# A change to a kernel

A Trainium2 kernel in raw Bass. Each change is traced through the code before it is run; then its result is given, and at the end why.

## The inputs

The reference program's inputs, by name, type and shape:

~~~text
r_x: float32 [1024, 2048]
ids: int32 [1024, 4]
tbl_0: float32 [1000, 4]
tbl_1: float32 [1000000, 4]
tbl_2: float32 [1000, 4]
tbl_3: float32 [1000000, 4]
W_top1: float32 [2560, 512]
b_top1: float32 [512]
W_top2: float32 [512, 256]
b_top2: float32 [256]
W_top3: float32 [256, 1]
L0_rec_er_W1: float32 [2048, 2048]
L0_rec_er_b1: float32 [2048]
L0_rec_er_g1: float32 [2048]
L0_rec_er_be1: float32 [2048]
L0_rec_er_W2: float32 [2048, 2048]
L0_rec_er_b2: float32 [2048]
L0_rec_ei_W1: float32 [2048, 2048]
L0_rec_ei_b1: float32 [2048]
L0_rec_ei_g1: float32 [2048]
L0_rec_ei_be1: float32 [2048]
L0_rec_ei_W2: float32 [2048, 2048]
L0_rec_ei_b2: float32 [2048]
L0_rec_Wq_r: float32 [512, 512]
L0_rec_bq_r: float32 [512]
L0_rec_Wq_i: float32 [512, 512]
L0_rec_bq_i: float32 [512]
L0_rec_Wk_r: float32 [512, 512]
L0_rec_bk_r: float32 [512]
L0_rec_Wk_i: float32 [512, 512]
L0_rec_bk_i: float32 [512]
L0_rec_Wv_r: float32 [512, 512]
L0_rec_bv_r: float32 [512]
L0_rec_Wv_i: float32 [512, 512]
L0_rec_bv_i: float32 [512]
L0_rec_Wo_r: float32 [512, 512]
L0_rec_bo_r: float32 [512]
L0_rec_Wo_i: float32 [512, 512]
L0_rec_bo_i: float32 [512]
L0_rec_int_Wr: float32 [4, 512, 512]
L0_rec_int_Wi: float32 [4, 512, 512]
L0_rec_meas_Mr: float32 [512, 512]
L0_rec_meas_Mi: float32 [512, 512]
L0_rec_post_W: float32 [512, 512]
L0_rec_post_b: float32 [512]
L0_rec_post_g: float32 [512]
L0_rec_post_be: float32 [512]
~~~

## The kernel

This version passes the check below. Parts that the changes do not touch are left out, as marked.

~~~python
from contextlib import ExitStack
import concourse.bass as bass
from concourse import mybir
F32 = mybir.dt.float32
F32R = mybir.dt.float32r
BF16 = mybir.dt.bfloat16
I32 = mybir.dt.int32
U32 = mybir.dt.uint32
ACT = mybir.ActivationFunctionType
ALU = mybir.AluOpType
AX_X = mybir.AxisListType.X
P = 128
B = 1024
IN = 2048
D = 512
NT = 4
H = 8
HD = D // H
BANK = 512
KT = IN // P
DK = D // P
GROUP = 4
CB = 128
CHUNKS = B // CB
TOK = CB * NT
# ... lines 26 to 30 left out
    def sb(self, name, shape, dt=F32):
        return self.ctx.enter_context(self.nc.sbuf_tensor(self.prefix + name, shape, dt))
    def psum(self, name, shape):
        return self.ctx.enter_context(self.nc.psum_tensor(self.prefix + name, shape, F32))
    def sem(self, name):
        return self.ctx.enter_context(self.nc.semaphore(self.prefix + name))
def encoders(nc, io, scratch, keep):
# ... lines 38 to 42 left out
    with ExitStack() as ctx:
# ... lines 44 to 75 left out
        stored = m.sem("stored")
# ... lines 77 to 86 left out
        pre = scratch["pre"]
# ... lines 88 to 106 left out
        def _(pool):
# ... lines 108 to 125 left out
            def store(g):
                for b in range(8):
                    pool.wait_ge(bank_free, 8 * g + 8 + b + 1)
                    pool.dma_start(pre[g, b // 2, :, (b % 2) * HALF:(b % 2 + 1) * HALF],
                                   out_stage[:, b, :]).then_inc(stored, 16)
# ... lines 131 to 136 left out
            pool.wait_ge(stored, 16 * 8 * W1_GROUPS)
# ... lines 138 to 144 left out
            pool.wait_ge(stored, 16 * 8 * GROUPS)
            pool.wait_ge(gathered, 16 * NT * CHUNKS)
        @block.scalar
        def _(act):
            act.sem_inc(bank_free, 8)
            act.wait_ge(consts_in, 48)
            def split_w(g, k):
                act.wait_ge(w_in[k % RING], 16 * (4 * g + k // RING + 1))
                act.activation(w_hi[:, k % RING, :], w_stage[:, k % RING, :],
                               ACT.Identity).then_inc(w_hi_done, 1)
# ... lines 155 to 157 left out
            def split_src(s, k):
                act.activation(src_hi[:, k, :], src_stage[:, k % SLOTS, :], ACT.Identity).then_inc(src_hi_done, 1)
            def evacuate(g, with_stats):
                act.activation(group_bias[:, :], bias[:, bass.ds(g * GROUP, GROUP)], ACT.Copy).then_inc(bias_set, 1)
                act.wait_ge(bias_set, g + 1)
                for b in range(8):
                    act.wait_ge(bank_ready, 8 * g + b + 1)
                    if with_stats:
                        if not isinstance(g, int) or b >= 2:
                            act.wait_ge(summed, 16 * g + 2 * b - 3)
                        act.activation(square[:, b % 2, :], acc[:, b, :], ACT.Square,
                                       bias=group_bias[:, b // 2:b // 2 + 1]).then_inc(squared, 1)
                    if not isinstance(g, int) or g > 0:
                        act.wait_ge(stored, 128 * g)
                    act.activation(out_stage[:, b, :], acc[:, b, :], ACT.Identity,
                                   bias=group_bias[:, b // 2:b // 2 + 1]).then_inc(bank_free, 1)
            def make_h(e, k):
                act.wait_ge(norm_done, KT * e + k + 1)
                act.activation(src_stage[:, k % SLOTS, :], src_stage[:, k % SLOTS, :], ACT.Gelu,
                               scale=ln_g[:, e * KT + k:e * KT + k + 1],
# ... lines 178 to 194 left out
            evacuate(0, True)
            with act.Fori(1, W1_GROUPS) as g:
# ... lines 197 to 200 left out
                evacuate(g, True)
# ... lines 202 to 205 left out
            for e in range(2):
# ... lines 207 to 215 left out
                evacuate(g, False)
                make_h(e, KT - 2)
                make_h(e, KT - 1)
                with act.Fori(g + 1, g + 4) as g:
# ... lines 220 to 223 left out
                    evacuate(g, False)
            for k in range(EARLY, KT):
                split_w_later(GROUPS - 1, k)
            evacuate(GROUPS - 1, False)
        @block.vector
        def _(dve):
            def split_w(g, k):
                dve.wait_ge(w_hi_done, 16 * g + k + 1)
                dve.tensor_tensor(w_lo[:, k % RING, :], w_stage[:, k % RING, :],
                                  w_hi[:, k % RING, :].bitcast(F32), ALU.subtract).then_inc(w_ready, 1)
            def split_src(s, k):
                dve.wait_ge(src_hi_done, KT * s + k + 1)
                dve.tensor_tensor(src_lo[:, k, :], src_stage[:, k % SLOTS, :], src_hi[:, k, :].bitcast(F32),
                                  ALU.subtract).then_inc(src_ready, 1)
            def add_stats(g, e):
                for b in range(8):
                    half = slice((b % 2) * HALF, (b % 2 + 1) * HALF)
                    dve.wait_ge(squared, 8 * g + b + 1)
                    if not isinstance(g, int) or b >= 2:
# ... lines 243 to 246 left out
                    if not isinstance(g, int) or b >= 2:
# ... lines 248 to 250 left out
            def normalise(e, k):
                dve.wait_ge(src_in[k % SLOTS], 16 * (KT // SLOTS * (e + 1) + k // SLOTS + 1))
                dve.tensor_tensor(src_stage[:, k % SLOTS, :], src_stage[:, k % SLOTS, :], stats[:, e, 0, :],
                                  ALU.subtract).then_inc(centred, 1)
# ... lines 255 to 272 left out
            for e in range(2):
# ... lines 274 to 280 left out
                dve.tensor_tensor(stats[:, e, 1, :], both(1), src_stage[:, e, :],
                                  ALU.subtract).then_inc(stats_dve, 1)
# ... lines 283 to 314 left out
        def _(pe):
            def gemm(g, source):
                for k in range(KT):
                    if not isinstance(g, int):
# ... lines 319 to 356 left out
def attention(nc, io, scratch, keep):
# ... lines 358 to 362 left out
    with ExitStack() as ctx:
        m = Mem(nc, ctx, "att_")
        stage = m.sb("stage", [P, 4, D])
# ... lines 366 to 379 left out
        out_st = m.sb("out_st", [P, 2, H, P])
# ... lines 381 to 385 left out
        tile_in = [m.sem(f"tile_in{i}") for i in range(4)]
        hi_done = m.sem("hi_done")
# ... lines 388 to 400 left out
        mixed = m.sem("mixed")
        mixed_out = m.sem("mixed_out")
        stored = [m.sem(f"stored{i}") for i in range(2)]
# ... lines 404 to 407 left out
        s_src = scratch["pre"]
        out = scratch["mixed"]
        def w_place(t):
            return t + DK if t < DK else t + 2 * DK
        def s_place(c, t):
            if isinstance(c, int) and c == 0:
                return t if t < DK else t + DK
            return None
        def first(c):
            return isinstance(c, int) and c == 0
# ... lines 418 to 422 left out
        def _(sp):
            sp.sem_inc(stored[0], 16)
            sp.sem_inc(stored[1], 16)
            sp.dma_start(qk_bias[:, :, :], io["b_qk"]).then_inc(w_bias_in, 16)
            sp.dma_start(v_bias[:, :], io["b_v"]).then_inc(w_bias_in, 16)
            def load_w(t):
                sp.wait_ge(split_done, w_place(t) - 3)
                sp.dma_start(stage[:, t % 4, :], io["w_qkv"][t]).then_inc(tile_in[t % 4], 16)
            def load(c, tiles):
                for t in tiles:
# ... lines 433 to 437 left out
                    src = s_src[9 + 4 * e:13 + 4 * e, kt, :, bass.ds(c * CB, CB)].rearrange("n p b -> p n b")
                    sp.dma_start(stage[:, t % 4, :].rearrange("p (n b) -> p n b", n=NT),
                                 src).then_inc(tile_in[t % 4], 16)
            def store(c, blk):
                sp.wait_ge(mixed_out, BLK * c + blk + 1)
                sp.dma_start(out[c, blk], out_st[:, blk % 2, :, :]).then_inc(stored[blk % 2], 16)
# ... lines 444 to 457 left out
            for i in range(2):
                sp.wait_ge(stored[i], 16 * (1 + CHUNKS * BLK // 2))
# ... lines 460 to 463 left out
        def _(act):
            act.sem_inc(bank_free[QI], 1)
            act.sem_inc(bank_free[KI], 1)
            act.wait_ge(w_bias_in, 32)
            act.activation(neg_bias[:, :], qk_bias[:, KI, :], ACT.Identity, scale=-1.0).then_inc(neg_set, 1)
            def split_w(t):
                act.wait_ge(tile_in[t % 4], 16 * (w_place(t) // 4 + 1))
                act.activation(w_hi[:, t // DK, t % DK, :], stage[:, t % 4, :], ACT.Identity).then_inc(hi_done, 1)
            def split_s(c, t):
                if s_place(c, t) is None:
                    act.wait_ge(tile_in[t % 4], 16 * (W_TILES // 4 + 2 * c + t // 4 + 1))
                else:
                    act.wait_ge(tile_in[t % 4], 16 * (s_place(c, t) // 4 + 1))
                act.activation(tokens(s_hi[:, t // DK, t % DK, :]), in_tokens(stage[:, t % 4, :]),
                               ACT.Identity).then_inc(hi_done, 1)
            def evacuate(c, mt):
                act.wait_ge(gemm_ready, 24 * c + 4 * mt + QI + 1)
                if not first(c) or mt >= 2:
                    act.wait_ge(scores_done, 4 * c + mt - 1)
                slot = mt % 2
                for h in range(2):
                    rows = slice(h * HD, (h + 1) * HD)
                    last = act.activation(q[HD:P, slot, h, :], ps[rows, QI, :], ACT.Identity,
                                          bias=qk_bias[rows, QI, mt:mt + 1])
                last.then_inc(bank_free[QI], 1)
                act.wait_ge(gemm_ready, 24 * c + 4 * mt + KI + 1)
                for h in range(2):
                    rows = slice(h * HD, (h + 1) * HD)
                    act.activation(kk[HD:P, slot, h, 0, :], ps[rows, KI, :], ACT.Identity,
                                   bias=qk_bias[rows, KI, mt:mt + 1])
                for h in range(2):
                    rows = slice(h * HD, (h + 1) * HD)
                    last = act.activation(kk[0:HD, slot, h, 1, :], ps[rows, KI, :], ACT.Identity, scale=-1.0,
                                          bias=neg_bias[rows, mt:mt + 1])
                last.then_inc(bank_free[KI], 1)
# ... lines 499 to 508 left out
            def chunk(c, last_chunk):
                evacuate(c, 0)
# ... lines 511 to 513 left out
                for mt in range(1, 4):
                    evacuate(c, mt)
# ... lines 516 to 523 left out
                act.activation(prob[:, :, :, :], prob[:, :, :, :], ACT.Exp, scale=HD ** -0.5).then_inc(exp_done, 1)
# ... lines 525 to 547 left out
        def _(dve):
            dve.sem_inc(bank_free[QR], 1)
            dve.sem_inc(bank_free[KR], 1)
# ... lines 551 to 553 left out
            def split_w(t):
                dve.wait_ge(hi_done, w_place(t) + 1)
                dve.tensor_tensor(w_lo[:, t // DK, t % DK, :], stage[:, t % 4, :],
                                  w_hi[:, t // DK, t % DK, :].bitcast(F32), ALU.subtract).then_inc(split_done, 1)
            def split_s(c, t):
                if s_place(c, t) is None:
                    dve.wait_ge(hi_done, W_TILES + 8 * c + t + 1)
                else:
                    dve.wait_ge(hi_done, s_place(c, t) + 1)
                dve.tensor_tensor(tokens(s_lo[:, t // DK, t % DK, :]), in_tokens(stage[:, t % 4, :]),
                                  tokens(s_hi[:, t // DK, t % DK, :].bitcast(F32)), ALU.subtract).then_inc(split_done, 1)
            def evacuate(c, mt):
                dve.wait_ge(gemm_ready, 24 * c + 4 * mt + QR + 1)
                if not first(c) or mt >= 2:
                    dve.wait_ge(scores_done, 4 * c + mt - 1)
                slot = mt % 2
                for h in range(2):
                    rows = slice(h * HD, (h + 1) * HD)
                    last = dve.tensor_scalar(q[0:HD, slot, h, :], ps[rows, QR, :], qk_bias[rows, QR, mt:mt + 1],
                                             None, ALU.add)
                last.then_inc(bank_free[QR], 1)
                dve.wait_ge(gemm_ready, 24 * c + 4 * mt + KR + 1)
                for h in range(2):
                    rows = slice(h * HD, (h + 1) * HD)
                    dve.tensor_scalar(kk[0:HD, slot, h, 0, :], ps[rows, KR, :], qk_bias[rows, KR, mt:mt + 1],
                                      None, ALU.add)
                for h in range(2):
                    rows = slice(h * HD, (h + 1) * HD)
                    last = dve.tensor_scalar(kk[HD:P, slot, h, 1, :], ps[rows, KR, :], qk_bias[rows, KR, mt:mt + 1],
                                             None, ALU.add)
                last.then_inc(bank_free[KR], 1)
# ... lines 585 to 595 left out
            def out_blk(c, blk):
                dve.wait_ge(mixed, BLK * c + blk + 1)
                dve.wait_ge(stored[blk % 2], 16 * (2 * c + blk // 2 + 1))
                pair = 4 + 2 * (blk % 2)
                dve.tensor_tensor(out_st[:, blk % 2, :, :],
                                  ps[:, pair:pair + 2, :].rearrange("p a (h n) -> p (a h) n", n=P),
                                  v_bias[:, :].unsqueeze(2).broadcast_to([P, H, P]), ALU.add).then_inc(mixed_out, 1)
            def chunk(c, last_chunk):
# ... lines 604 to 606 left out
                evacuate(c, 0)
# ... lines 608 to 610 left out
                for mt in range(1, 4):
                    evacuate(c, mt)
# ... lines 613 to 619 left out
                dve.tensor_tensor(flat, flat, wide_peak, ALU.subtract).then_inc(shifted, 1)
# ... lines 621 to 632 left out
                if not first(c):
                    dve.wait_ge(mixed, BLK * c)
# ... lines 635 to 658 left out
        def _(pe):
# ... lines 660 to 704 left out
            def mix(c, blk):
# ... lines 706 to 716 left out
                last.then_inc(mixed, 1)
# ... lines 718 to 725 left out
                for blk in range(BLK):
                    mix(c, blk)
            chunk(0)
            with pe.Fori(1, CHUNKS) as c:
                chunk(c)
def out_proj(nc, io, scratch, keep, int_w):
    AHEAD = 6
    QB = 32 // NT
    with ExitStack() as ctx:
        m = Mem(nc, ctx, "out_")
        stage = m.sb("stage", [P, 2, DK, TOK])
        w_hi = m.sb("w_hi", [P, 2, DK, D], F32R)
        w_lo = m.sb("w_lo", [P, 2, DK, D], F32R)
# ... lines 739 to 744 stand in the diff
        bias_in = m.sem("bias_in")
        tile_in = [m.sem(f"tile_in{i}") for i in range(2)]
        w_in = [m.sem(f"w_in{i}") for i in range(2)]
        hi_done = m.sem("hi_done")
        split_done = m.sem("split_done")
        ready = m.sem("ready")
        free = m.sem("free")
        stored = [m.sem(f"stored{i}") for i in range(2)]
        int_in = [m.sem(f"int_in{i}") for i in range(2)]
# ... lines 754 to 760 stand in the diff
        @block.sync
        def _(sp):
            sp.dma_start(bias[:, :, :], io["b_o"]).then_inc(bias_in, 16)
            def load(c):
                for r in range(2):
                    if isinstance(c, int) and c == 0:
                        sp.dma_start(w_stage(r), io["w_o"][r]).then_inc(w_in[r], 16)
                    else:
                        sp.wait_ge(split_done, 2 * c + r + 1)
                    for odd in range(2):
                        for blk in range(NT):
# ... lines 772 to 783 stand in the diff
                    sp.wait_ge(int_split, 2 * c + i + 1)
                    sp.dma_start(int_stage[:, i, :, :], io["w_int"][2 * c + i]).then_inc(int_in[i], 16)
                load(c + 1)
                store(c)
            for c in range(AHEAD, CHUNKS - 1):
                load(c + 1)
# ... lines 790 to 805 stand in the diff
                                   ps[:, 4 * r + mt, :].rearrange("p (g n b) -> p n g b", n=NT, b=QB),
                                   ACT.Identity, bias=bias[:, r, mt:mt + 1]).then_inc(free, 1)
            for r in range(2):
                act.wait_ge(w_in[r], 16)
# ... lines 810 to 820 stand in the diff
                dve.wait_ge(hi_done, place(c, r))
                dve.tensor_tensor(x_lo[:, r, :, :], stage[:, r, :, :], x_hi[:, r, :, :].bitcast(F32),
                                  ALU.subtract).then_inc(split_done, 1)
            def split_int(c, i):
                tile = (slice(None), bass.ds(2 * c + i, 1), slice(None), slice(None))
                staged = int_stage[:, i:i + 1, :, :]
                dve.wait_ge(int_in[i], 16 * c + 16)
                dve.tensor_scalar(int_w["hi"][tile], staged, 1.0, None, ALU.mult).then_inc(int_hi, 1)
                dve.wait_ge(int_hi, 2 * c + i + 1)
                dve.tensor_tensor(int_w["lo"][tile], staged, int_w["hi"][tile].bitcast(F32),
                                  ALU.subtract).then_inc(int_split, 1)
            dve.sem_inc(int_split, 2)
            for r in range(2):
                dve.wait_ge(hi_done, place(0, r) - 1)
                dve.tensor_tensor(w_lo[:, r, :, :], w_stage(r), w_hi[:, r, :, :].bitcast(F32),
                                  ALU.subtract).then_inc(split_done, 1)
# ... lines 837 to 849 stand in the diff
                for r in range(2):
                    pe.wait_ge(split_done, place(c, r))
                    for mt in range(DK):
                        pe.wait_ge(free, 8 * c + 4 * r + mt + 1)
                        for kt in range(DK):
                            hi = w_hi[:, r, kt, mt * P:(mt + 1) * P]
                            lo = w_lo[:, r, kt, mt * P:(mt + 1) * P]
                            pe.matmul(ps[:, 4 * r + mt, :], hi, x_hi[:, r, kt, :], start=kt == 0, stop=False)
                            pe.matmul(ps[:, 4 * r + mt, :], hi, x_lo[:, r, kt, :], start=False, stop=False)
                            last = pe.matmul(ps[:, 4 * r + mt, :], lo, x_hi[:, r, kt, :], start=False,
                                             stop=kt == DK - 1)
                        last.then_inc(ready, 1)
            chunk(0)
            with pe.Fori(1, CHUNKS) as c:
                chunk(c)
def interference(nc, io, scratch, keep, int_w):
    RE, IM, NEG = range(3)
# ... lines 867 to 869 left out
    TILES = NT * CHUNKS
    TINY = 1e-36
    ZERO_SQ = 1.0201e-36
    with ExitStack() as ctx:
        m = Mem(nc, ctx, "int_")
        stage = m.sb("stage", [P, 2, 2, D])
        a_hi = m.sb("a_hi", [P, 2, 3, D], F32R)
        a_lo = m.sb("a_lo", [P, 2, 3, D], F32R)
# ... lines 878 to 884 left out
        sup = m.sb("sup", [P, 2, D])
# ... lines 886 to 893 left out
        HALF, HC = B // 2, CHUNKS // 2
        M_TILES = DK // 2
        as_tiles = lambda t: t.rearrange("p a b n -> p (a b) n")
        x_of = lambda part, comp: as_tiles(int_w[part][:, 2 * comp:2 * comp + 2, :, :])
        m_of = lambda part, t: int_w[part][:, 6 + t, :, :]
# ... lines 899 to 901 left out
        tile_in = [m.sem(f"tile_in{i}") for i in range(2)]
        hi_done = m.sem("hi_done")
        w_split = m.sem("w_split")
        a_split = m.sem("a_split")
        neg_done = m.sem("neg_done")
        ready = m.sem("ready")
        free = m.sem("free")
# ... lines 909 to 926 left out
        norm_step = m.sem("norm_step")
        norm_root = m.sem("norm_root")
        sup_scaled = m.sem("sup_scaled")
        stored = m.sem("stored")
        half_in = m.sem("half_in")
        meas_hi = m.sem("meas_hi")
        meas_split = m.sem("meas_split")
        turned = m.sem("turned")
        x_hi_done = m.sem("x_hi_done")
        x_split = m.sem("x_split")
        x_neg = m.sem("x_neg")
        measured = m.sem("measured")
        meas_sq = m.sem("meas_sq")
# ... lines 940 to 946 stand in the diff
        def before(p):
            new = sum(first for q in range(p) for _, _, first in terms(q))
            return new, 2 * p - new
        TERMS = before(N_PAIRS)[1]
        BEGUN = (2, 2, 3, 4)
        def ahead(c, i):
            return (c + 1, i + 1) if i < 3 else (c + 2, 0)
        def first(c):
            return isinstance(c, int) and c == 0
        def exists(c, i):
            return not isinstance(c, int) or NT * (c + 1) + i + 1 < TILES
        def staged(c, n):
            early = isinstance(c, int) and NT * c + n < 2
            return NT * c + n + 1 + (0 if early else W_LOADS)
        @block.sync
# ... lines 962 to 975 stand in the diff
            load(0, 0)
# ... lines 977 to 983 stand in the diff
            for n in (2, 3):
# ... lines 985 to 991 stand in the diff
                    if i == 1 and not first(c):
                        store(c - 1)
# ... lines 994 to 1000 stand in the diff
                chunk(c)
            chunk(CHUNKS - 2)
            load_meas(0)
            load_meas(1)
            sp.wait_ge(ready, TILES)
            sp.wait_ge(stored, 16 * (HC + 1))
            for c in range(HC):
                sp.dma_start(half_sup[:, c, :, :], dst[c]).then_inc(half_in, 16)
            load_meas(2)
            load_meas(3)
            store(CHUNKS - 2)
            store(CHUNKS - 1)
            for mt in range(DK):
                sp.wait_ge(amp_sq, mt + 1)
                sp.dma_start(scratch["amp"][mt], amp[:, mt, :]).then_inc(amp_stored, 16)
            sp.wait_ge(stored, 16 * (CHUNKS + 1))
            sp.wait_ge(amp_stored, 16 * DK)
        @block.gpsimd
        def _(pool):
            nc.gpsimd.memset(quarter[:, :], 0.25).then_inc(quarter_set, 1)
            pool.wait_ge(quarter_set, 1)
            nc.gpsimd.memset(quarter[:, ::NT + 1], 1.0).then_inc(quarter_set, 1)
            pool.wait_ge(quarter_set, 2)
            nc.gpsimd.tensor_tensor(strength[:, :].rearrange("p (c x) -> p c x", c=CHUNKS),
                                    strength[:, :].rearrange("p (c x) -> p c x", c=CHUNKS),
                                    quarter[:, :].unsqueeze(1).broadcast_to([P, CHUNKS, NT * NT]),
                                    ALU.mult).then_inc(quarter_set, 1)
        @block.scalar
        def _(act):
            act.sem_inc(free, NT)
            def split_hi(c, n):
                early = isinstance(c, int) and NT * c + n < 2
# ... lines 1033 to 1042 stand in the diff
                act.wait_ge(ready, NT * c + n + 1)
                act.wait_ge(spent, NT * c + n + 1)
                act.activation(unit[:, :, n, :], ps[:, 2 * n:2 * n + 2, :], ACT.Square).then_inc(squares, 1)
                act.activation(z[:, :, n, :], ps[:, 2 * n:2 * n + 2, :], ACT.Copy).then_inc(free, 1)
            def inverse(c, n):
                act.wait_ge(sq_sum, NT * c + n + 1)
                act.activation(unit[:, 0, n, :], w[:, n, :], ACT.Abs_reciprocal_sqrt).then_inc(rough, 1)
                act.wait_ge(rough, NT * c + n + 1)
                act.activation(unit[:, 1, n, :], unit[:, 0, n, :], ACT.Square).then_inc(rough_sq, 1)
            def begin_weights(c, p):
                act.wait_ge(cosine, N_PAIRS * c + p + 1)
                for a, b, is_first in terms(p):
                    if is_first:
                        act.activation(w[:, b, :], f[:, p % 2, :], ACT.Identity, scale=s_now[:, a, b:b + 1],
                                       bias=s_now[:, b, b:b + 1]).then_inc(begun, 1)
            def norm_squares(c):
                act.wait_ge(spent, NT * c + 2 * NT)
                act.activation(unit[:, :, NT - 1, :], sup[:, :, :], ACT.Square,
# ... lines 1061 to 1064 left out
            def scale_sup(c):
                act.wait_ge(norm_step, 3 * c + 3)
                act.activation(sup[:, :, :], sup[:, :, :], ACT.Identity, scale=norm[:, 3:4]).then_inc(sup_scaled, 1)
            def split_meas(t):
                act.wait_ge(tile_in[t % 2], 16 * ((TILES + W_LOADS) // 2 + t // 2 + 1))
                act.wait_ge(ready, TILES)
                act.activation(m_of("hi", t), stage[:, t % 2, :, :], ACT.Identity).then_inc(meas_hi, 1)
            def x_part(part):
                act.wait_ge(turned, part + 1)
                act.activation(x_of("hi", part), ps[:, 4 * part:4 * part + 4, :], ACT.Identity).then_inc(x_hi_done, 1)
            def negate():
                act.wait_ge(x_hi_done, 2)
                act.activation(x_of("hi", NEG), x_of("hi", IM).bitcast(F32), ACT.Identity,
                               scale=-1.0).then_inc(x_hi_done, 1)
                act.wait_ge(x_split, 2)
                act.activation(x_of("lo", NEG), x_of("lo", IM).bitcast(F32), ACT.Identity,
                               scale=-1.0).then_inc(x_neg, 1)
# ... lines 1082 to 1088 left out
            def chunk(c):
                last = isinstance(c, int) and c == CHUNKS - 1
# ... lines 1091 to 1103 left out
                if last:
                    x_part(IM)
# ... lines 1106 to 1134 left out
            for t in range(W_LOADS):
                act.wait_ge(tile_in[t % 2], 16 * (t // 2 + 2))
                act.activation(w3_hi[:, t, :, :], stage[:, t % 2, :, :], ACT.Identity).then_inc(hi_done, 1)
# ... lines 1138 to 1150 left out
            x_part(RE)
# ... lines 1152 to 1160 left out
        def _(dve):
            dve.sem_inc(spent, NT)
# ... lines 1163 to 1165 left out
                                         op0=ALU.add, op1=ALU.add).then_inc(sq_sum, 1)
            def unit_vector(c, n):
                tile = NT * c + n
                dve.wait_ge(sq_sum, tile + 1)
                dve.tensor_scalar(is_zero[:, n, :], w[:, n, :], ZERO_SQ, 4.0, ALU.is_le,
                                  ALU.mult).then_inc(flagged, 1)
                dve.wait_ge(rough_sq, tile + 1)
                dve.tensor_tensor(w[:, n, :], w[:, n, :], unit[:, 1, n, :], ALU.mult).then_inc(refined, 1)
                dve.wait_ge(refined, 2 * tile + 1)
                dve.scalar_tensor_tensor(out=w[:, n, :], in0=w[:, n, :], scalar=3.0, in1=unit[:, 0, n, :],
                                         op0=ALU.subtract, op1=ALU.mult).then_inc(refined, 1)
                dve.wait_ge(refined, 2 * tile + 2)
                dve.wait_ge(free, tile + NT + 1)
                dve.tensor_tensor(unit[:, :, n, :], z[:, :, n, :],
# ... lines 1180 to 1187 stand in the diff
                                  ALU.subtract).then_inc(meas_split, 1)
            def pair(c, p):
                i, j = PAIRS[p]
                done = N_PAIRS * c + p + 1
                dve.wait_ge(units, NT * c + j + 1)
                if p:
                    dve.wait_ge(cosine, done - 1)
                dve.tensor_tensor(prod[:, :, :], unit[:, :, i, :], unit[:, :, j, :], ALU.mult).then_inc(multiplied, 1)
                dve.wait_ge(flagged, NT * c + j + 1)
                dve.tensor_tensor(either[:, :], is_zero[:, i, :], is_zero[:, j, :], ALU.add).then_inc(either_set, 1)
                dve.wait_ge(multiplied, done)
                if p >= 2:
                    dve.wait_ge(begun, NT * c + before(p - 1)[0])
                dve.tensor_tensor(f[:, p % 2, :], prod[:, 0, :], prod[:, 1, :], ALU.add).then_inc(dotted, 1)
# ... lines 1202 to 1215 left out
            def apply(c, n, terms_done):
                dve.wait_ge(weighted, TERMS * c + terms_done)
                out = z[:, :, n, :]
                if n == 0:
                    dve.wait_ge(stored, 16 * c + 16)
                    out = sup[:, :, :]
                dve.tensor_tensor(out, z[:, :, n, :], w[:, n, :].unsqueeze(1).broadcast_to([P, 2, D]),
                                  ALU.mult).then_inc(spent if n == 0 else applied, 1)
                if n:
                    dve.wait_ge(applied, 3 * c + n)
                    dve.wait_ge(spent, NT * c + NT + n)
                    dve.tensor_tensor(sup[:, :, :], sup[:, :, :], z[:, :, n, :], ALU.add).then_inc(spent, 1)
# ... lines 1228 to 1230 left out
            def norm_refine(c):
# ... lines 1232 to 1235 left out
                dve.scalar_tensor_tensor(out=norm[:, 3:4], in0=norm[:, 3:4], scalar=3.0, in1=norm[:, 2:3],
                                         op0=ALU.subtract, op1=ALU.mult).then_inc(norm_step, 1)
            def x_rest(part):
                dve.wait_ge(x_hi_done, part + 1)
                dve.tensor_tensor(x_of("lo", part), ps[:, 4 * part:4 * part + 4, :],
                                  x_of("hi", part).bitcast(F32), ALU.subtract).then_inc(x_split, 1)
            def chunk(c):
                last = isinstance(c, int) and c == CHUNKS - 1
# ... lines 1244 to 1258 left out
                if last:
                    x_rest(IM)
# ... lines 1261 to 1292 left out
            for t in range(W_LOADS):
                dve.wait_ge(hi_done, t + 3)
                dve.tensor_tensor(w3_lo[:, t, :, :], stage[:, t % 2, :, :], w3_hi[:, t, :, :].bitcast(F32),
                                  ALU.subtract).then_inc(w_split, 1)
# ... lines 1297 to 1308 left out
            x_rest(RE)
# ... lines 1310 to 1314 left out
                dve.tensor_tensor(amp[:, mt, :], amp[:, mt, :], im_sq[:, mt % 2, :], ALU.add).then_inc(amp_sq, 1)
        @block.tensor
        def _(pe):
            def weights(n, part, kt):
                if n < 3:
                    t = n * 4 + part * 2 + kt // 2
                    return int_w["hi"][:, t, kt % 2, :], int_w["lo"][:, t, kt % 2, :]
                return w3_hi[:, part * 2 + kt // 2, kt % 2, :], w3_lo[:, part * 2 + kt // 2, kt % 2, :]
            with pe.Fori(0, CHUNKS) as c:
                for n in range(NT):
                    R, I = ps[:, 2 * n, :], ps[:, 2 * n + 1, :]
                    pe.wait_ge(a_split, NT * c + n + 1)
                    pe.wait_ge(free, NT * c + n + 1)
# ... lines 1328 to 1333 stand in the diff
                            cols = slice(kt * CB, (kt + 1) * CB)
                            hi, lo = a_hi[:, n % 2, comp, cols], a_lo[:, n % 2, comp, cols]
                            for out, part in outs:
                                wh, wl = weights(n, part, kt)
                                pe.matmul(out, hi, wh, start=comp == RE and kt == 0, stop=False)
                                pe.matmul(out, hi, wl, start=False, stop=False)
                                last = pe.matmul(out, lo, wh, start=False, stop=comp != RE and kt == DK - 1)
                    last.then_inc(ready, 1)
            pe.wait_ge(half_in, 16 * HC)
            for part in (RE, IM):
                pe.wait_ge(free, TILES + 2 * part + 2)
                for kt in range(DK):
                    for c in range(HC):
                        last = pe.transpose(ps[:, 4 * part + kt, c * P:(c + 1) * P],
                                            half_sup[:, c, part, kt * P:(kt + 1) * P], keep["ident"][:, :])
                last.then_inc(turned, 1)
            for mt in range(DK):
# ... lines 1351 to 1353 left out
                for bank, wt, comp in ((real, 0, RE), (imag, M_TILES, RE), (imag, 0, IM), (real, M_TILES, NEG)):
                    if comp == NEG:
                        pe.wait_ge(x_neg, 1)
                    else:
                        pe.wait_ge(x_split, comp + 1)
                    pe.wait_ge(meas_split, wt + M_TILES)
                    for kt in range(DK):
                        cols = slice(mt * P, (mt + 1) * P)
                        hi, lo = m_of("hi", wt + kt // 2)[:, kt % 2, cols], m_of("lo", wt + kt // 2)[:, kt % 2, cols]
                        x_hi, x_lo = x_of("hi", comp)[:, kt, :], x_of("lo", comp)[:, kt, :]
                        pe.matmul(ps[:, bank, :], hi, x_hi, start=comp == RE and kt == 0, stop=False)
                        pe.matmul(ps[:, bank, :], hi, x_lo, start=False, stop=False)
                        last = pe.matmul(ps[:, bank, :], lo, x_hi, start=False, stop=comp != RE and kt == DK - 1)
                    if comp != RE:
                        last.then_inc(measured, 1)
def head(nc, io, scratch, keep):
    HALF = B // 2
    HC = HALF // CB
    RE, IM, NEG = range(3)
# ... lines 1373 to 1375 left out
    with ExitStack() as ctx:
# ... lines 1377 to 1380 left out
        sup = m.sb("sup", [P, HC, 2, D])
# ... lines 1382 to 1430 left out
        stored = m.sem("stored")
        block = ctx.enter_context(nc.Block())
        src, top_part, out = scratch["sup"], scratch["pre"], io["out"]
        T_AMP, T_Z, T_H1 = 0, DK, 2 * DK
        @block.sync
        def _(sp):
# ... lines 1437 to 1440 left out
            for c in range(HC):
                sp.dma_start(sup[:, c, :, :], src[HC + c]).then_inc(sup_in, 16)
            for i, t in enumerate(W_ORDER):
# ... lines 1444 to 1446 left out
                if i == 1:
                    sp.dma_start(amp[:, :, :], scratch["amp"].rearrange("k p b -> p k b")).then_inc(amp_in, 16)
# ... lines 1449 to 1451 left out
            for hb in range(2):
                sp.wait_ge(top3_out, hb + 1)
                sp.dma_start(out[hb], y[0:1, hb, :]).then_inc(stored, 16)
            sp.wait_ge(stored, 32)
        @block.gpsimd
        def _(pool):
            nc.gpsimd.memset(mean_w[:, :], 1.0 / D).then_inc(mean_set, 1)
            for hb in range(2):
                for mt in range(DK):
                    pool.wait_ge(var, 4 * hb + 1)
                    nc.gpsimd.tensor_tensor(act_a[:, mt, :], act_a[:, mt, :], stat[:, 0, :],
                                            ALU.subtract).then_inc(centred, 1)
        @block.scalar
        def _(act):
            def split_w(i):
                act.wait_ge(w_in[i % 2], 16 * (i // 2 + 1))
                w = 2 * W_ORDER[i]
                act.activation(w_hi[:, w:w + 2, :], w_stage[:, i % 2, :, :], ACT.Identity).then_inc(w_hi_done, 1)
            def x_part(part):
                act.wait_ge(turned, part + 1)
                act.activation(x_hi[:, part, :, :], ps[:, 4 * part:4 * part + 4, :], ACT.Identity).then_inc(x_hi_done, 1)
            def negate():
                act.wait_ge(x_hi_done, 2)
                act.activation(x_hi[:, NEG, :, :], x_hi[:, IM, :, :].bitcast(F32), ACT.Identity,
                               scale=-1.0).then_inc(x_hi_done, 1)
                act.wait_ge(x_split, 2)
                act.activation(x_lo[:, NEG, :, :], x_lo[:, IM, :, :].bitcast(F32), ACT.Identity,
                               scale=-1.0).then_inc(x_neg, 1)
# ... lines 1480 to 1487 left out
            def amplitude(hb, mt):
# ... lines 1489 to 1496 left out
                act.activation(c_hi[:, mt, :], amp[:, mt, :], ACT.Identity).then_inc(c_hi_done, 1)
            def post(hb):
                for mt in range(DK):
                    act.wait_ge(posted, 4 * hb + mt + 1)
                    act.activation(act_a[:, mt, :], ps[:, 4 + mt, :], ACT.Identity,
# ... lines 1502 to 1507 left out
            def z(hb):
                for mt in range(DK):
                    act.wait_ge(normed, 4 * hb + mt + 1)
                    act.activation(act_a[:, mt, :], act_a[:, mt, :], ACT.Gelu, scale=bias[:, 1, mt:mt + 1],
                                   bias=bias[:, 2, mt:mt + 1]).then_inc(gelu, 1)
                    act.wait_ge(gelu, 4 * hb + mt + 1)
                    act.activation(c_hi[:, mt, :], act_a[:, mt, :], ACT.Identity).then_inc(c_hi_done, 1)
# ... lines 1515 to 1526 left out
            x_part(RE)
            x_part(IM)
# ... lines 1529 to 1560 left out
        def _(dve):
            def split_w(i):
                dve.wait_ge(w_hi_done, i + 1)
                w = 2 * W_ORDER[i]
                dve.tensor_tensor(w_lo[:, w:w + 2, :], w_stage[:, i % 2, :, :],
                                  w_hi[:, w:w + 2, :].bitcast(F32), ALU.subtract).then_inc(w_split, 1)
            def x_part(part):
                dve.wait_ge(x_hi_done, part + 1)
                dve.tensor_tensor(x_lo[:, part, :, :], ps[:, 4 * part:4 * part + 4, :],
                                  x_hi[:, part, :, :].bitcast(F32), ALU.subtract).then_inc(x_split, 1)
# ... lines 1571 to 1573 left out
            def split_c(hb, before, mt, x):
                dve.wait_ge(c_hi_done, 12 * hb + before + mt + 1)
                dve.tensor_tensor(c_lo[:, mt, :], x[:, mt, :], c_hi[:, mt, :].bitcast(F32),
                                  ALU.subtract).then_inc(c_split, 1)
# ... lines 1578 to 1585 left out
            def variance(hb):
# ... lines 1587 to 1591 left out
                dve.tensor_tensor(stat[:, 1, :], ps[:, 5, :], stat[:, 2, :], ALU.subtract).then_inc(var, 1)
# ... lines 1593 to 1604 left out
            def top1_out(hb):
# ... lines 1606 to 1609 left out
                for mt in range(DK):
                    dve.wait_ge(c_hi_done, 12 * hb + T_H1 + mt + 1)
                    dve.scalar_tensor_tensor(out=c_lo[:, mt, :], in0=act_b[:, mt, :], scalar=0.0,
                                             in1=c_hi[:, mt, :].bitcast(F32), op0=ALU.max,
                                             op1=ALU.subtract).then_inc(c_split, 1)
            x_part(RE)
            x_part(IM)
# ... lines 1617 to 1640 left out
        def _(pe):
# ... lines 1642 to 1646 left out
            def turn(part):
                for kt in range(DK):
                    for c in range(HC):
                        last = pe.transpose(ps[:, 4 * part + kt, c * P:(c + 1) * P],
                                            sup[:, c, part, kt * P:(kt + 1) * P], keep["ident"][:, :])
                last.then_inc(turned, 1)
            def measure(mt, steps):
# ... lines 1654 to 1656 left out
                order = ((real, MEAS_R, RE), (imag, MEAS_I, RE), (imag, MEAS_R, IM), (real, MEAS_I, NEG))
                for step in steps:
                    bank, w, comp = order[step]
                    if comp == NEG:
                        pe.wait_ge(x_neg, 1)
                    pe.wait_ge(w_split, 4 if w == MEAS_R else 6)
                    for kt in range(DK):
                        last = product(bank, w + kt, slice(mt * P, (mt + 1) * P), x_hi[:, comp, kt, :],
                                       x_lo[:, comp, kt, :], comp == RE and kt == 0, comp != RE and kt == DK - 1)
                    if comp != RE:
# ... lines 1667 to 1699 left out
            turn(RE)
            turn(IM)
# ... lines 1702 to 1704 left out
            means(0)
            measure(1, range(4))
            measure(2, range(4))
            top_1(0)
            measure(3, range(2))
            top_2(0)
            top_3(0)
            measure(3, range(2, 4))
            post(1)
            means(1)
            top_1(1)
            top_2(1)
            top_3(1)
def build(nc, io):
# ... lines 1719 to 1725 stand in the diff
    with ExitStack() as ctx:
        m = Mem(nc, ctx, "keep_")
        keep = {
            "ident": m.sb("ident", [P, P]),
            "ids": m.sb("ids", [P, CHUNKS, NT], I32),
            "strength": m.sb("strength", [P, CHUNKS * NT * NT]),
        }
        encoders(nc, io, scratch, keep)
        attention(nc, io, scratch, keep)
        with ExitStack() as later:
            w = Mem(nc, later, "int_")
            int_w = {part: w.sb("w_" + part, [P, 12, 2, D], F32R) for part in ("hi", "lo")}
            out_proj(nc, io, scratch, keep, int_w)
            interference(nc, io, scratch, keep, int_w)
        head(nc, io, scratch, keep)
def kernel(**inputs):
# ... lines 1742 to 1775 left out
    io = {name: nc.dram_tensor(name, a.shape, mybir.dt.from_np(a.dtype), kind="ExternalInput").ap()
          for name, a in arrays.items()}
    y = nc.dram_tensor("y", (2, 1, B // 2), F32, kind="ExternalOutput").ap()
# ... lines 1779 to 1782 left out
~~~

## The check

Each version is built for the chip and then run in the instruction-level simulator with its race detector on. The run must end, and the outputs must be finite and agree with the reference within bounds. A version can fail by a data race, a semaphore race, a deadlock, NaN or inf, wrong values, a read of memory that it has not written, or a refusal by the build. The simulator fills memory that was never written with NaN and refuses most reads of bytes that still belong to an earlier tile.

## Change 1, to the kernel above

~~~diff
--- before.py
+++ after.py
@@ -739,6 +739,7 @@
         x_hi = m.sb("x_hi", [P, 2, DK, TOK], F32R)
         x_lo = m.sb("x_lo", [P, 2, DK, TOK], F32R)
         out_st = m.sb("out_st", [P, 2, NT, DK, CB])
+        im_st = m.sb("im_st", [P, 2, NT, DK, CB], F32R)
         int_stage = m.sb("int_stage", [P, 2, 2, D])
         bias = m.sb("bias", [P, 2, DK])
         ps = m.psum("ps", [P, 8, BANK])
@@ -754,7 +755,9 @@
         int_hi = m.sem("int_hi")
         int_split = m.sem("int_split")
         block = ctx.enter_context(nc.Block())
-        src, dst = scratch["mixed"], scratch["attn"]
+        src, dst, dst_im = scratch["mixed"], scratch["attn"], scratch["attn_im"]
+        im_hi = m.sem("im_hi")
+        im_lo = m.sem("im_lo")
         w_stage = lambda r: out_st[:, r, :, :, :].rearrange("p n k b -> p n (k b)")
         def place(c, r):
             return 2 * (r + 1) if isinstance(c, int) and c == 0 else 2 * c + r + 3
@@ -772,12 +775,16 @@
                             sp.dma_start(stage[odd * HD:(odd + 1) * HD, r, :, blk * P:(blk + 1) * P],
                                          src[c, blk, r * HD:(r + 1) * HD, odd::2, :]).then_inc(tile_in[r], 16)
             def store(c):
-                for r in range(2):
-                    sp.wait_ge(free, 8 * c + 4 * r + 12)
-                    sp.dma_start(dst[c, r].rearrange("n p x -> p n x"),
-                                 out_st[:, r, :, :, :].rearrange("p n k b -> p n (k b)")).then_inc(stored[r], 16)
+                sp.wait_ge(free, 8 * c + 12)
+                sp.dma_start(dst[c].rearrange("n p x -> p n x"),
+                             out_st[:, 0, :, :, :].rearrange("p n k b -> p n (k b)")).then_inc(stored[0], 16)
+                sp.wait_ge(im_lo, c + 2)
+                for part in range(2):
+                    sp.dma_start(dst_im[c, part].rearrange("n p x -> p n x"),
+                                 im_st[:, part, :, :, :].bitcast(F32).rearrange("p n k b -> p n (k b)")).then_inc(stored[1], 16)
             sp.sem_inc(stored[0], 16)
-            sp.sem_inc(stored[1], 16)
+            sp.sem_inc(stored[1], 32)
+            sp.sem_inc(im_lo, 1)
             load(0)
             with sp.Fori(0, AHEAD) as c:
                 for i in range(2):
@@ -790,16 +797,23 @@
                 store(c)
             store(CHUNKS - 1)
             for r in range(2):
-                sp.wait_ge(stored[r], 16 * (CHUNKS + 1))
+                sp.wait_ge(stored[r], 16 * (r + 1) * (CHUNKS + 1))
         @block.scalar
         def _(act):
             act.sem_inc(free, 8)
             act.wait_ge(bias_in, 16)
+            def split_im(c):
+                act.wait_ge(stored[1], 32 * (c + 1))
+                act.wait_ge(free, 8 * c + 16)
+                act.activation(im_st[:, 0, :, :, :], out_st[:, 1, :, :, :], ACT.Identity).then_inc(im_hi, 1)
             def split_x(c, r):
                 act.wait_ge(tile_in[r], 128 * (c + 1))
                 act.activation(x_hi[:, r, :, :], stage[:, r, :, :], ACT.Identity).then_inc(hi_done, 1)
             def evacuate(c, r):
-                act.wait_ge(stored[r], 16 * (c + 1))
+                if r == 0:
+                    act.wait_ge(stored[0], 16 * (c + 1))
+                else:
+                    act.wait_ge(im_lo, c + 1)
                 for mt in range(DK):
                     act.wait_ge(ready, 8 * c + 4 * r + mt + 1)
                     act.activation(out_st[:, r, :, mt, :].rearrange("p n (g b) -> p n g b", b=QB),
@@ -810,11 +824,14 @@
                 act.activation(w_hi[:, r, :, :], w_stage(r), ACT.Identity).then_inc(hi_done, 1)
                 split_x(0, r)
             with act.Fori(0, CHUNKS - 1) as c:
-                for r in range(2):
-                    evacuate(c, r)
-                    split_x(c + 1, r)
+                evacuate(c, 0)
+                split_x(c + 1, 0)
+                evacuate(c, 1)
+                split_x(c + 1, 1)
+                split_im(c)
             for r in range(2):
                 evacuate(CHUNKS - 1, r)
+            split_im(CHUNKS - 1)
         @block.vector
         def _(dve):
             def split_x(c, r):
@@ -837,13 +854,21 @@
                 split_x(0, r)
             for r in range(2):
                 split_int(0, r)
+            def split_im(c):
+                dve.wait_ge(im_hi, c + 1)
+                dve.tensor_tensor(im_st[:, 1, :, :, :], out_st[:, 1, :, :, :], im_st[:, 0, :, :, :].bitcast(F32),
+                                  ALU.subtract).then_inc(im_lo, 1)
             with dve.Fori(1, AHEAD) as c:
                 for r in range(2):
                     split_x(c, r)
+                split_im(c - 1)
+                for r in range(2):
                     split_int(c, r)
             for c in range(AHEAD, CHUNKS):
                 for r in range(2):
                     split_x(c, r)
+                split_im(c - 1)
+            split_im(CHUNKS - 1)
         @block.tensor
         def _(pe):
             def chunk(c):
@@ -940,7 +965,8 @@
         amp_sq = m.sem("amp_sq")
         amp_stored = m.sem("amp_stored")
         block = ctx.enter_context(nc.Block())
-        src, dst = scratch["attn"], scratch["sup"]
+        src, src_im, dst = scratch["attn"], scratch["attn_im"], scratch["sup"]
+        im_in = [m.sem(f"im_in{i}") for i in range(2)]
         strength = keep["strength"]
         def terms(p):
             return [(a, b, all(b not in q for q in PAIRS[:p])) for a, b in (PAIRS[p], PAIRS[p][::-1])]
@@ -962,14 +988,17 @@
         def _(sp):
             sp.sem_inc(stored, 16)
             def load(c, n):
-                sp.dma_start(stage[:, n % 2, :, :], src[c, :, n].rearrange("r p x -> p r x")
-                             ).then_inc(tile_in[n % 2], 16)
+                sp.dma_start(stage[:, n % 2, RE, :], src[c, n]).then_inc(tile_in[n % 2], 16)
+                if not isinstance(c, int) or NT * c + n >= 2:
+                    sp.wait_ge(ready, NT * c + n - 1)
+                sp.dma_start(a_hi[:, n % 2, IM, :].bitcast(F32), src_im[c, 0, n]).then_inc(im_in[n % 2], 16)
+                sp.dma_start(a_lo[:, n % 2, IM, :].bitcast(F32), src_im[c, 1, n]).then_inc(im_in[n % 2], 16)
             def store(c):
                 sp.wait_ge(sup_scaled, c + 1)
                 sp.dma_start(dst[c], sup[:, :, :]).then_inc(stored, 16)
             def load_meas(t):
                 if t < 2:
-                    sp.wait_ge(neg_done, TILES)
+                    sp.wait_ge(a_split, TILES)
                 else:
                     sp.wait_ge(meas_split, t - 1)
                 sp.dma_start(stage[:, t % 2, :, :], io["w_head"][t]).then_inc(tile_in[t % 2], 16)
@@ -977,7 +1006,7 @@
             load(0, 1)
             for t in range(W_LOADS):
                 if t < 2:
-                    sp.wait_ge(neg_done, t + 1)
+                    sp.wait_ge(a_split, t + 1)
                 else:
                     sp.wait_ge(w_split, t - 1)
                 sp.dma_start(stage[:, t % 2, :, :], io["w_int"][12 + t]).then_inc(tile_in[t % 2], 16)
@@ -985,7 +1014,7 @@
                 sp.wait_ge(w_split, n + 1)
                 load(0, n)
             for n in range(3):
-                sp.wait_ge(neg_done, NT + n - 1)
+                sp.wait_ge(a_split, NT + n - 1)
                 load(1, n)
             def chunk(c):
                 for i in range(4):
@@ -994,7 +1023,7 @@
                     if not isinstance(c, int) or NT * (c + 1) + i + 3 < TILES:
                         n = (i + 3) % NT
                         d = c + 1 + (i + 3) // NT
-                        sp.wait_ge(neg_done, NT * d + n - 1)
+                        sp.wait_ge(a_split, NT * d + n - 1)
                         load(d, n)
             chunk(0)
             with sp.Fori(1, CHUNKS - 2) as c:
@@ -1033,10 +1062,10 @@
                 act.wait_ge(tile_in[n % 2], 16 * (2 * c + n // 2 + 1 + (0 if early else W_LOADS // 2)))
                 if not early:
                     act.wait_ge(ready, NT * c + n - 1)
-                act.activation(a_hi[:, n % 2, 0:2, :], stage[:, n % 2, :, :], ACT.Identity).then_inc(hi_done, 1)
-                act.activation(a_hi[:, n % 2, NEG, :], stage[:, n % 2, IM, :], ACT.Identity, scale=-1.0)
+                act.activation(a_hi[:, n % 2, RE, :], stage[:, n % 2, RE, :], ACT.Identity).then_inc(hi_done, 1)
             def split_neg(c, n):
-                act.wait_ge(a_split, NT * c + n + 1)
+                act.wait_ge(im_in[n % 2], 32 * (2 * c + n // 2 + 1))
+                act.activation(a_hi[:, n % 2, NEG, :], a_hi[:, n % 2, IM, :].bitcast(F32), ACT.Identity, scale=-1.0)
                 act.activation(a_lo[:, n % 2, NEG, :], a_lo[:, n % 2, IM, :].bitcast(F32), ACT.Identity,
                                scale=-1.0).then_inc(neg_done, 1)
             def take(c, n):
@@ -1180,8 +1209,8 @@
                                   w[:, n, :].unsqueeze(1).broadcast_to([P, 2, D]), ALU.mult).then_inc(units, 1)
             def split_lo(c, n):
                 dve.wait_ge(hi_done, staged(c, n))
-                dve.tensor_tensor(a_lo[:, n % 2, 0:2, :], stage[:, n % 2, :, :],
-                                  a_hi[:, n % 2, 0:2, :].bitcast(F32), ALU.subtract).then_inc(a_split, 1)
+                dve.tensor_tensor(a_lo[:, n % 2, RE, :], stage[:, n % 2, RE, :],
+                                  a_hi[:, n % 2, RE, :].bitcast(F32), ALU.subtract).then_inc(a_split, 1)
             def split_meas(t):
                 dve.wait_ge(meas_hi, t + 1)
                 dve.tensor_tensor(m_of("lo", t), stage[:, t % 2, :, :], m_of("hi", t).bitcast(F32),
@@ -1328,6 +1357,8 @@
                     if n == 3:
                         pe.wait_ge(w_split, W_LOADS)
                     for comp, outs in ((RE, ((R, 0), (I, 1))), (IM, ((I, 0),)), (NEG, ((R, 1),))):
+                        if comp == IM:
+                            pe.wait_ge(im_in[n % 2], 32 * (2 * c + n // 2 + 1))
                         if comp == NEG:
                             pe.wait_ge(neg_done, NT * c + n + 1)
                         for kt in range(DK):
@@ -1719,7 +1750,8 @@
     scratch = {
         "pre": nc.dram_tensor("pre", (17, GROUP, P, B), F32).ap(),
         "mixed": nc.dram_tensor("mixed", (CHUNKS, NT, P, H, P), F32).ap(),
-        "attn": nc.dram_tensor("attn", (CHUNKS, 2, NT, P, DK * CB), F32).ap(),
+        "attn": nc.dram_tensor("attn", (CHUNKS, NT, P, DK * CB), F32).ap(),
+        "attn_im": nc.dram_tensor("attn_im", (CHUNKS, 2, NT, P, DK * CB), F32).ap(),
         "amp": nc.dram_tensor("amp", (DK, P, B // 2), F32).ap(),
         "sup": nc.dram_tensor("sup", (CHUNKS, P, 2, D), F32).ap(),
     }
~~~

### Trace

1. Hunks in order.
- `out_proj` tiles: adds `im_st`, `[P, 2, NT, DK, CB]` F32R.
- `out_proj` names: adds DRAM `attn_im` as `dst_im`, and semaphores `im_hi` and `im_lo`.
- `store`: `out_st` row 0 goes to `dst[c]` on `stored[0]`. Both `im_st` parts go to `dst_im` on `stored[1]`, 32 per chunk. Seeds are `stored[1]` 32 and `im_lo` 1.
- Act: adds `split_im`; `evacuate(c, 1)` gates on `im_lo`; the loop is written out and ends with `split_im(c)`.
- DVE: `split_im` writes `im_st[:, 1]`.
- `interference`: adds `im_in[2]`. `load` brings RE into `stage` and the imaginary parts straight into `a_hi`/`a_lo`. SP waits move from `neg_done` to `a_split`. Hi and lo splits shrink. PE waits on `im_in`.
- `build`: `attn` loses its r dimension and `attn_im` is added.

2. Store counts. Chunk 0: Act `split_im(0)` waits `stored[1] >= 32` (the seed) and `free >= 16` (seed 8 plus 8 evacuations). DVE waits `im_hi >= 1` and raises `im_lo` to 2. SP waits `im_lo >= 2`, then issues two DMAs, taking `stored[1]` to 64. Chunk 3: Act needs 128, which is the seed plus the stores of chunks 0 to 2. Final wait for r=1: 16·2·9 = 288 = 32 + 8·32. Row 0: 16·9 = 144, which also matches.

3. Could one of the two DMAs sharing `stored[1]` satisfy the count early? Each Act wait asks for every increment issued so far, and the next pair needs `im_lo`, which follows that wait. Only the full total passes. `out_st` row 1 is rewritten after `im_lo >= c + 1`, meaning DVE's last read of chunk c-1 is done, and Act's own read precedes DVE's through `im_hi`.

4. Does the `out_proj` loop cycle? Take c=3. SP's `store(3)` needs `im_lo >= 5`, from DVE `split_im(3)` in DVE trip 4. Before it, DVE runs `split_x(4, r)`, whose data `load(4)` was issued ahead of `store(3)`, and `split_int(3, i)`, whose DMA also came earlier in SP trip 3. Act `split_im(3)` follows `evacuate(3, 1)` and `split_x(4, 1)`, which need PE chunk 3 and loaded tiles. DVE trips 1 to 5 and 6, 7 cover `split_im(0..6)`; the trailing call covers 7. There is no cycle.

5. `w_stage(r)` aliases `out_st`, which `evacuate(0, 1)` now overwrites with `im_lo >= 1` already met by the seed. It also waits for `ready >= 5`. PE reaches r=1 only after `split_done >= place(0, 1)` = 4, and DVE's read of `w_stage(1)` is among those four. That closes the alias.

6. Interference slots. Tile T=4c+n reuses slot n%2 from T-2. `sp.wait_ge(ready, NT * c + n - 1)` asks for T-1 finished tiles, which includes T-2. For T=2 it asks for 1, for T=7 it asks for 6, for T=31 it asks for 30. PE finished T-2 only after `neg_done`, so Act's negating reads are over as well. `im_in` for T is 32·(2c + n//2 + 1): T=0 gives 32, T=2 gives 64, T=7 gives 128. Each slot receives 32 per tile, and the next pair follows `ready`.

7. Could SP's new `ready` wait block something Act needs first? T's RE load is issued before the wait of T itself, after the wait `ready >= T-2` of the previous load. Act's `split_hi` of T itself waits `ready >= T-1`. For T=2, PE must finish tile 0, which needs `neg_done >= 1`. The placement of `split_neg(0, 0)` in Act is in left-out lines, so this is not settled further.

8. Stage reuse under `a_split`: stage is read by Act (`split_hi`, RE) and DVE (`split_lo`, after `hi_done`). The negation no longer reads stage, so `a_split >= t+1` covers both readers. `load_meas` with `a_split >= 32` likewise.

9. Operands: `out_st` and `im_st` are both SBUF at partition 0, and F32R outputs of Act and DVE already appear as `w_hi`, `w_lo`. DMA views are bitcast to F32 on both sides, so no cast occurs on SP. Shapes: `src_im[c, 0, n]` is [128, 512], matching `a_hi[:, n % 2, IM, :]`; the written `(k b)` order is 4·128 = 512.

10. Space in `out_proj`, bytes per partition. TOK = 512.
- keep: `ident` 512, `ids` 128, `strength` 512, total 1152.
- `int_w`: two of 12·2·512·4 = 49152, total 98304.
- `stage`, `w_hi`, `w_lo`, `x_hi`, `x_lo`, `out_st`: six of 16384 = 98304.
- `im_st`: 2·4·4·128·4 = 16384.
- `int_stage`: 8192. `bias`: 32.
Before the change: 1152 + 98304 + 98304 + 8192 + 32 = 205984. After: 222368.

11. What is the limit? The Trainium skill's SBUF page gives 224 KiB active on trn2, less a 16 KiB DMA-descriptor scratch: about 208 KiB. The old sum leaves about 6,800 bytes. The new sum exceeds it by about 9,500. Against the raw 229376 it would fit, so the carve-out decides. The kernel issues DMAs from `pool.dma_start`, which uses those rings. Whether a left-out line near the creation of `nc` shrinks the scratch is not visible.

12. Can lifetimes overlap to save it? All `out_proj` tiles enter one `ExitStack` and live to its end, with `keep` and `int_w` outside it and still open. Encoder and attention stacks have closed, so they add nothing. The alias `w_stage` over `out_st` in the old code saves exactly 16384 bytes; without it the old sum would have been 222368, the very total now demanded. That is consistent with a limit of about 208 KiB making the alias necessary.

13. Weighing: the synchronisation of both phases closes on the printed lines, apart from the unseen Act order in step 7. The space sum is certain on every schedule and is met during the build, when `im_st` or a tile after it is allocated. The forecast is that the build will refuse the kernel for lack of SBUF; the remaining doubt is a scratch size set in an unseen line.

Verdict before the run: the build refuses it (chance of passing: 9 in 100).

### Result

The version passed the check. It also gave the right result on a Trainium2 chip.

## Why change 1 passed

A near version deadlocked:

~~~text
DeadlockException: Deadlock detected!
simulate(): machine quiescent with 6 timeline(s) still parked — deadlock:
  Core 0: DVE waits for SP, SP waits for DVE.
  The program has branches, so an instruction said to be still to come may never run.
  Core 0: DVE is stuck at I-10277 (FusedRegOps, just before kernel.py:845): out_int_in0 (Sem171) is 16 and must be >= 32. SP I-6637 (DMACopy, kernel.py:792) adds 16 on each pass of its loop, and SP is stuck in that loop at I-10270.
[cut]
~~~

From that version to this one:

~~~diff
--- before.py
+++ after.py
@@ -862,6 +862,7 @@
                 for r in range(2):
                     split_x(c, r)
+                split_im(c - 1)
+                for r in range(2):
                     split_int(c, r)
-                split_im(c - 1)
             for c in range(AHEAD, CHUNKS):
                 for r in range(2):
~~~

The easiest place to break is the order inside DVE's `with dve.Fori(1, AHEAD) as c:`. SP issues the `w_int` copies for pass c, then `load(c + 1)`, then `store(c)`. `store(0)` waits `im_lo >= 2`: one from the seed, one from DVE's `split_im(0)`.

In the passing version, DVE pass 1 runs `split_x(1, r)`, whose data `load(1)` was issued before `store(0)`, and then `split_im(c - 1)`. Act's half needs no `split_int`. So `im_lo` reaches 2, `store(0)` goes on, and SP's pass 1 issues the copies that `split_int(1, r)` awaits.

The near version ran `split_int(c, r)` first. At c = 1 that is `dve.wait_ge(int_in[i], 16 * c + 16)`, or 32 for i = 0. The message reports `out_int_in0` at 16, short of 32, with the missing 16 due from an SP `DMACopy` in SP's loop. SP is likely parked at `sp.wait_ge(im_lo, c + 2)` in `store(0)`; the message does not name that wait. DVE waits for SP and SP for DVE. The rule comes from the code: each engine stops at its first unmet wait, and what it would issue later never arrives. The space sum, 222368 bytes, is also below 229376.

The trace in hindsight. Step 11 went wrong: "Against the raw 229376 it would fit, so the carve-out decides." The sum of 222368 is right, but the skill page's roughly 208 KiB usable was taken as this builder's limit. The accepted build and the chip run disagree with that figure here; why is not shown.

Step 12 added false support. Without the `w_stage` alias the old sum would be 222368, which also fits 229376, so the alias says nothing about the limit.

The printed uses in `interference` hinted otherwise. `keep`, `int_w`, `stage`, `a_hi`, `a_lo` and `sup`, with `w3_hi`, `w3_lo`, `unit`, `z`, `w` and `is_zero` sized by their indexing as separate fp32 tiles, come to 218240 bytes, already over 208 KiB. This is suggestive only, as some may be views.

Step 4 reached no cycle correctly, but never named the order of `split_im(c - 1)` before `split_int(c, r)` as what prevents one. The space fault it named does not exist in the passing version.

To carry over. When a store gains a wait on another engine's new step, place that step before any wait there on a copy the storing queue issues after the store. Check a space limit taken from a page against what the passing kernel's other phases already appear to allocate.
